# A change to a kernel

A Trainium2 kernel in raw Bass. Each change is traced through the code before it is run; then its result is given, and at the end why.

## The inputs

From the reference program:

~~~python
kernel_name = 'mk_gnn_resnorm_d4_gnn_r32_080f7c'
~~~

The reference program's inputs, by name, type and shape:

~~~text
x: float32 [50000, 160]
src: int32 [50000]
dst: int32 [50000]
edge_attr_16: float32 [50000, 16]
edge_attr_3: float32 [50000, 3]
edge_attr_4: float32 [50000, 4]
edge_attr_64: float32 [50000, 64]
edge_attr_8: float32 [50000, 8]
node_vec1: float32 [50000, 1]
L0_gnn_ln1_w0: float32 [64]
L0_gnn_ln1_b0: float32 [64]
L0_gnn_ln1_w1: float32 [32]
L0_gnn_ln2_w0: float32 [64]
L0_gnn_ln2_b0: float32 [64]
L0_gnn_ln2_w1: float32 [32]
L0_gnn_msrc_ws: float32 [64, 64]
L0_gnn_msrc_wv: float32 [32, 32]
L0_gnn_mdst_ws: float32 [64, 64]
L0_gnn_mdst_bs: float32 [64]
L0_gnn_mdst_wv: float32 [32, 32]
L0_gnn_rw1: float32 [64, 64]
L0_gnn_rb1: float32 [64]
L0_gnn_rg1: float32 [64]
L0_gnn_rbe1: float32 [64]
L0_gnn_rw2: float32 [64, 64]
L0_gnn_rb2: float32 [64]
L0_gnn_rg2: float32 [64]
L0_gnn_rbe2: float32 [64]
L0_gnn_rw3: float32 [64, 224]
L0_gnn_roff: float32 [224]
L0_gnn_lin_ws: float32 [96, 128]
L0_gnn_lin_bs: float32 [128]
L0_gnn_lin_wv: float32 [128, 32]
L0_gnn_alpha_dot: float32 [8, 8]
L0_gnn_proj_ws: float32 [64, 64]
L0_gnn_proj_bs: float32 [64]
L0_gnn_proj_wv: float32 [32, 32]
L0_gnn_f1_ws: float32 [64, 192]
L0_gnn_f1_bs: float32 [192]
L0_gnn_f1_wv: float32 [32, 64]
L0_gnn_f2_ws: float32 [128, 64]
L0_gnn_f2_bs: float32 [64]
L0_gnn_f2_wv: float32 [64, 32]
L1_gnn_Wfc1: float32 [16, 64]
L1_gnn_Wfc2: float32 [64, 192]
L1_gnn_Wsc0: float32 [64, 64]
L1_gnn_Wsc1: float32 [32, 32]
L1_gnn_Wl1_0: float32 [64, 64]
L1_gnn_Wl1_1: float32 [32, 32]
L1_gnn_Wl2_s: float32 [96, 64]
L1_gnn_Wl2_v: float32 [96, 32]
L1_gnn_Wa: float32 [96, 1]
L2_gnn_sc_w0: float32 [64, 64]
L2_gnn_sc_w1: float32 [32, 32]
L2_gnn_lin1_w0: float32 [64, 64]
L2_gnn_lin1_w1: float32 [32, 32]
L2_gnn_fc_w1: float32 [8, 64]
L2_gnn_fc_w2: float32 [64, 192]
L2_gnn_lin2_w0: float32 [96, 64]
L2_gnn_lin2_w1: float32 [96, 32]
L2_gnn_lin3_w: float32 [96, 1]
L3_gnn_lin1_ws: float32 [64, 64]
L3_gnn_lin1_wv: float32 [32, 32]
L3_gnn_fc_w1: float32 [64, 64]
L3_gnn_fc_w2: float32 [64, 224]
L3_gnn_sc_ws: float32 [64, 96]
L3_gnn_sc_wv: float32 [32, 32]
L3_gnn_lin2_ws: float32 [96, 96]
L3_gnn_lin2_wv: float32 [128, 32]
~~~

## The kernel

This version passes the check below. Parts that the changes do not touch are left out, as marked.

~~~python
from contextlib import ExitStack
import numpy as np
import concourse.bass as bass
from concourse import mybir
F32 = mybir.dt.float32
I32 = mybir.dt.int32
ALU = mybir.AluOpType
ACT = mybir.ActivationFunctionType
AX_X = mybir.AxisListType.X
P = 128
CHUNK = 512
TILES = CHUNK // P
C0, C1 = 64, 32
D = C0 + 3 * C1
XS = 4 * C0
XD = 4 * D
XW = XD + 8
# ... lines 18 to 50 left out
SCALES = [
# ... lines 52 to 71 left out
    def __init__(self, sem, unit=1, credit=2):
        self.sem, self.unit, self.count, self.credit = sem, unit, credit, credit
    def after(self, n):
        return (n + self.count) * self.unit
# ... lines 76 to 79 left out
        self.g, self.slot, self.quad, self.half, self.quarter = g, k % 2, k % 4, half, quarter
def pipeline(eng, chunks, stages):
    most = max(d for _, d in stages)
    lead = most + (-most) % 4
    rounds = (chunks - lead) // 4
    def static(t):
        for stage, d in stages:
            if 0 <= t - d < chunks:
                stage(Step(t - d, t - d, (t - d) // 2, (t - d) // 4))
    for t in range(lead):
        static(t)
    with eng.Fori(0, rounds) as i:
        for k in range(4):
            for stage, d in stages:
                c = lead + k - d
                stage(Step(i * 4 + c, c, i * 2 + c // 2, i + c // 4))
    for t in range(lead + 4 * rounds, chunks + most):
        static(t)
def ahead(g, k, chunks):
    return min(g + k, chunks) if type(g) is int else g + k
def gnn_kernel(nc, inp, out):
    chunks = inp["x"].shape[0]
    nodes = chunks * CHUNK
    tiles = chunks * TILES
    ctx = ExitStack()
    def sb(name, shape, dt=F32, own=None):
        return (own or ctx).enter_context(nc.sbuf_tensor(name, shape, dt))
    def two(name, shape, dt=F32, own=None):
        return [sb(f"{name}_{k}", shape, dt, own) for k in range(2)]
    def four(name, shape):
        return [sb(f"{name}_{k}", shape) for k in range(4)]
    def signal(name, unit=1, credit=96):
        s = Signal(ctx.enter_context(nc.semaphore(name)), unit, credit)
        signals.append(s)
        return s
    def slots(name, unit, credit=2):
        return [signal(f"{name}_{k}", unit, credit) for k in range(2)]
    def dram(name, shape, dt=F32):
        return nc.dram_tensor(name, shape, dt).ap()
    signals = []
    with ctx:
        src_table, dst_table = dram("src_table", [nodes, D]), dram("dst_table", [nodes, D])
        x_rows = [inp["x"]] + [dram(f"x_rows_{k}", [chunks, P, XW]) for k in (1, 2, 3)]
        e_rows = [None] + [dram(f"e_rows_{k}", [nodes, EROW]) for k in (1, 2, 3)]
        seg_rows = [dram(f"seg_rows_{k}", [nodes + tiles + P, SUM_COLS[k]]) for k in range(4)]
# ... lines 125 to 130 stand in the diff
        def W(name, rows=None, cols=None):
            r, c = SHAPES[name]
            r0, r1 = rows or (0, r)
# ... lines 134 to 140 stand in the diff
        dst_row = two("dst_row", [P, TILES, P], I32)
        attr = four("attr", [P, TILES, 6])
# ... lines 143 to 151 left out
        stats = four("stats", [P, 96])
        fm, bm = two("fm", [HEADS, CHUNK]), two("bm", [HEADS, CHUNK])
        psum = ctx.enter_context(nc.psum_tensor("banks", [P, 8, 512], F32))
# ... lines 155 to 165 left out
        attr_in = slots("attr_in", 16)
        idx_in = slots("idx_in", 16)
        edge_in = slots("edge_in", 48)
        rows_in, rows_b_in = slots("rows_in", 64, 0), slots("rows_b_in", 64, 0)
        pre_in, table_out, hid_in, vec_in = (slots("pre_in", 16), slots("table_out", 32),
# ... lines 171 to 176 left out
        of_quad = [len(range(k, chunks, 4)) for k in range(4)]
        of_pair = [len(range(k, chunks // 2, 2)) for k in range(2)]
        soft_in = [signal(f"soft_in_{k}", 48, 2) for k in range(4)]
        cols_in = [signal(f"cols_in_{k}", 16, 2) for k in range(2)]
# ... lines 181 to 186 stand in the diff
        e_mm, e_sb = signal("e_mm"), signal("e_sb")
        w_mm, w_sb = signal("w_mm"), signal("w_sb")
        agg_mm, agg_sb = signal("agg_mm"), signal("agg_sb")
        post_mm, res_sb = signal("post_mm"), signal("res_sb")
        mid_step, pre_step, sum_step = signal("mid_step"), signal("pre_step"), signal("sum_step")
# ... lines 192 to 196 left out
        root_sb, root2_sb = signal("root_sb"), signal("root2_sb")
        bias_sb, norm_sb = signal("bias_sb"), signal("norm_sb")
        logit_mm, logit_sb = signal("logit_mm"), signal("logit_sb")
        h1_mm, h2_mm, v1_mm, v2_mm, r1_mm, r2_mm = (signal(n) for n in ("h1_mm", "h2_mm", "v1_mm", "v2_mm", "r1_mm", "r2_mm"))
        sq1_sb, sq2_sb, all1_sb, all2_sb = signal("sq1_sb"), signal("sq2_sb"), signal("all1_sb"), signal("all2_sb")
        var1_step, var2_step, ln1_step, ln2_step = (signal("var1_step"), signal("var2_step"),
                                                    signal("ln1_step"), signal("ln2_step"))
        silu1_sb, silu2_sb = signal("silu1_sb"), signal("silu2_sb")
        leaky_step = signal("leaky_step")
# ... lines 206 to 211 stand in the diff
            def __init__(self, sig, g, per_chunk):
                self.sig, self.sem, self.n, self.per_chunk = sig, sig.sem, 0, per_chunk
                self.first = g * per_chunk
            def did(self, _):
                self.n += 1
                return self.n
            def after(self, n):
                return self.sig.after(self.first + n)
            def end(self):
                assert self.n == self.per_chunk, (self.n, self.per_chunk)
        def spread(ap, axis, shape):
            return ap.unsqueeze(axis).broadcast_to(shape)
        def each_part(of):
            return of.unsqueeze(1).unsqueeze(3).broadcast_to([P, 3, TILES, C1])
        def precompute(eng, *values):
            for v in values:
                if type(v) is not int:
                    eng.compute_val(v)
# ... lines 230 to 243 left out
        def messages(dve, chain, es, ev, w, attr6, to, with_scalar, crossed):
# ... lines 245 to 254 left out
            outer = chain.did(dve.tensor_tensor(factor, w[:, :, 64:128], es, ALU.mult).then_inc(chain.sem, 1))
# ... lines 256 to 290 left out
        def mix(pe, to, of, w_s, w_v, cols=P):
# ... lines 292 to 298 left out
        def edge_layer(layer):
# ... lines 300 to 302 left out
            steps = 10 + 4 * crossed
# ... lines 304 to 331 left out
                def _(pool):
                    def gather(s):
                        precompute(pool, idx_in[s.slot].after(s.half + 1), mid_step.after((s.g - 3) * steps))
                        pool.wait_ge(ready.sem, 1)
                        pool.wait_ge(idx_in[s.slot].sem, idx_in[s.slot].after(s.half + 1))
                        pool.wait_ge(mid_step.sem, mid_step.after((s.g - 3) * steps))
                        for t in range(TILES):
                            pool.indirect_dma_start(
                                erow[s.quad][:, t, 0:EROW], None, table,
                                bass.IndirectOffsetOnAxis(idx[s.slot][:, t:t + 1], 0),
                            ).then_inc(rows_in[s.slot].sem, 16)
                    pipeline(pool, chunks, [(gather, 0)])
# ... lines 344 to 481 left out
                def _(sp):
                    edges = table[0:nodes, :].rearrange("(c p t) k -> c p t k", p=P, t=TILES)
                    for edge, to in ((0, join_h), (P - 1, join_t)):
                        sp.dma_start(to[0:chunks], edges[:, edge]).then_inc(join_in.sem, 16)
                    sp.wait_ge(join_sum.sem, join_sum.after(1))
                    sp.dma_start(table[nodes:nodes + tiles, :].rearrange("(c t) k -> c t k", t=TILES),
                                 join_o[0:chunks]).then_inc(join_out.sem, 16)
                    sp.wait_ge(join_out.sem, join_out.after(1))
                @block.tensor
                def _(pe):
                    pe.wait_ge(join_in.sem, join_in.after(2))
                    sums = tiled(0, cols)
                    for b in range(TILES):
                        of = join_mask[0:chunks].rearrange("p a (c t) -> p a t c", t=TILES)
                        for a in range(TILES):
                            last = pe.matmul(sums[0:chunks, b, :], of[:, a, b, :], join_t[0:chunks, a, :],
                                             start=(a == 0), stop=(a == TILES - 1))
                    last.then_inc(join_mm.sem, 1)
                @block.vector
                def _(dve):
                    dve.wait_ge(join_in.sem, join_in.after(2))
                    dve.wait_ge(join_mm.sem, join_mm.after(1))
                    dve.tensor_tensor(join_o[0:chunks], tiled(0, cols)[0:chunks], join_h[0:chunks],
                                      ALU.add).then_inc(join_sum.sem, 1)
# ... lines 506 to 509 left out
        def load_nodes(sp, s, table, done, steps, pre_steps, turned=None):
# ... lines 511 to 561 left out
        def root(pool, s, at, n, done, steps, sig, later=0):
# ... lines 563 to 607 left out
        def node_layer(layer):
            table = x_rows[layer]
            sc_cols = 128 if layer < 3 else 192
            with_e = layer < 3
# ... lines 612 to 618 left out
            with nc.Block() as block:
                @block.sync
                def _(sp):
# ... lines 622 to 627 left out
                    loads = (lambda s: load_nodes(sp, s, table, sum_step, sum_steps, pre_steps, xt_mm), 0)
# ... lines 629 to 690 left out
                def _(pool):
                    pipeline(pool, chunks, [
                        (lambda s: gather_sums(pool, s, layer, sum_step, sum_steps), 0),
                        (lambda s: root(pool, s, 32, TILES, sum_step, sum_steps, root2_sb), 2)])
                @block.vector
                def _(dve):
# ... lines 697 to 742 left out
                    def combine(s):
# ... lines 744 to 784 left out
                                                            by_part(x[:, XS:XD]), ALU.add).then_inc(chain.sem, 1))
# ... lines 786 to 792 stand in the diff
            for sig in (xt_mm, xt_sb, sc_mm, root2_sb, bias_sb, norm_sb):
# ... lines 794 to 807 left out
        def node_pre():
            pre_steps, scale_steps = 2 * TILES + 4, 5
            with ExitStack() as own, nc.Block() as block:
# ... lines 811 to 813 left out
                normed, squares = two("normed", [P, XD], own=own), two("squares", [P, XD - XS], own=own)
# ... lines 815 to 872 left out
                def _(pool):
                    pipeline(pool, chunks, [
                        (lambda s: place_rows(pool, s, where, (0, 1)), 0),
                        (lambda s: root(pool, s, 32, 2 * TILES, pre_step, pre_steps, root_sb), 0)])
                    for k in range(2):
                        pool.wait_ge(placed[k].sem, placed[k].after(of_pair[k]))
# ... lines 879 to 924 left out
        def edge_logits():
            steps, leaky_steps = 2 + 7 + 4, 5
            with ExitStack() as own, nc.Block() as block:
                h1_t, h2_t = two("h1_t", [P, 2 * P], own=own), two("h2_t", [P, 2 * P], own=own)
# ... lines 929 to 938 stand in the diff
                pen = two("pen", [HEADS, CHUNK], own=own)
                lg, top = ([sb(f"{n}_{k}", [HEADS, CHUNK], own=own) for k in range(4)] for n in ("lg", "top"))
                rows_v = [sb(f"rows_v_{k}", [P, TILES, D], own=own) for k in range(4)]
                VAR, SECOND = 2 * P, 2 * P
                @block.sync
                def _(sp):
                    def load_scalars(s):
                        precompute(sp, h1_mm.after(s.g - 1))
                        sp.wait_ge(ready.sem, 1)
                        sp.wait_ge(h1_mm.sem, h1_mm.after(s.g - 1))
# ... lines 949 to 960 stand in the diff
                        sp.wait_ge(rows_in[s.slot].sem, rows_in[s.slot].after(s.half))
                        sp.wait_ge(rows_b_in[s.slot].sem, rows_b_in[s.slot].after(s.half))
                        sp.dma_start(idx[s.slot][:], inp["edge_idx"][bass.ds(s.g, 1)].rearrange("o p t -> (o p) t")) \
                            .then_inc(idx_in[s.slot].sem, 16)
                    def load_penalties(s):
                        precompute(sp, fmax_sb.after(s.g - 1))
                        sp.wait_ge(ready.sem, 1)
                        sp.wait_ge(fmax_sb.sem, fmax_sb.after(s.g - 1))
                        sp.dma_start(pen[s.slot][:], pen_dram[0, bass.ds(s.g * CHUNK, CHUNK)].partition_broadcast(HEADS)) \
                            .then_inc(pre_in[s.slot].sem, 16)
                    def store_values(s):
                        precompute(sp, leaky_step.after((s.g + 1) * leaky_steps))
                        sp.wait_ge(ready.sem, 1)
                        sp.wait_ge(leaky_step.sem, leaky_step.after((s.g + 1) * leaky_steps))
                        sp.dma_start(values_dram[bass.ds(s.g, 1)].rearrange("o p c -> (o p) c"),
                                     rows_v[s.quad][:].rearrange("p t c -> p (t c)")).then_inc(values_quad[s.quad].sem, 16)
                    def store_tops(s):
                        precompute(sp, fmax_sb.after(s.g + 1), logit_sb.after(s.g + 1))
                        sp.wait_ge(ready.sem, 1)
                        sp.wait_ge(fmax_sb.sem, fmax_sb.after(s.g + 1))
                        sp.wait_ge(logit_sb.sem, logit_sb.after(s.g + 1))
# ... lines 982 to 988 stand in the diff
                        sp.wait_ge(tops_quad[k].sem, tops_quad[k].after(of_quad[k]))
                @block.gpsimd
                def _(pool):
                    def gather(s):
                        precompute(pool, idx_in[s.slot].after(s.half + 1), mid_step.after((s.g - 1) * steps))
                        pool.wait_ge(ready.sem, 1)
                        pool.wait_ge(idx_in[s.slot].sem, idx_in[s.slot].after(s.half + 1))
                        pool.wait_ge(mid_step.sem, mid_step.after((s.g - 1) * steps))
                        for table, to, first, sig in ((src_table, work, 0, rows_in), (dst_table, y, TILES, rows_b_in)):
                            for t in range(TILES):
                                pool.indirect_dma_start(
                                    to[s.slot][:, t, :], None, table,
                                    bass.IndirectOffsetOnAxis(idx[s.slot][:, first + t:first + t + 1], 0),
# ... lines 1002 to 1008 stand in the diff
                            pool.wait_ge(ready.sem, 1)
                            pool.wait_ge(var1_step.sem, var1_step.after(s.g + 1))
# ... lines 1011 to 1021 stand in the diff
                    def spread_roots(s, of, to, sig):
                        for k in range(2):
# ... lines 1024 to 1040 stand in the diff
                        precompute(pe, hid_in[s.slot].after(s.half + 1), sq1_sb.after(s.g), var1_step.after(s.g))
                        pe.wait_ge(ready.sem, 1)
                        pe.wait_ge(hid_in[s.slot].sem, hid_in[s.slot].after(s.half + 1))
                        pe.wait_ge(sq1_sb.sem, sq1_sb.after(s.g))
# ... lines 1045 to 1055 stand in the diff
                        pe.wait_ge(ready.sem, 1)
                        pe.wait_ge(done.sem, done.after(s.g + 1))
# ... lines 1058 to 1061 left out
                    def messages_t(s):
                        pe.wait_ge(mid_step.sem, mid_step.after((s.g + 1) * steps))
# ... lines 1064 to 1101 left out
                def _(act):
                    def roots_all(s, at, to, mm, sig, root_n):
                        precompute(act, root_sb.after(root_n), mm.after(s.g))
                        act.wait_ge(ready.sem, 1)
                        act.wait_ge(root_sb.sem, root_sb.after(root_n))
                        act.wait_ge(mm.sem, mm.after(s.g))
                        act.activation(to[:, :].rearrange("p (t c) -> p t c", t=TILES),
                                       spread(stats[s.slot][:, at:at + 4], 2, [P, TILES, 64]), ACT.Copy).then_inc(sig.sem, 1)
                    def squares(s, at, bias, mm, h, to, sig, norm, n, var):
                        act.wait_ge(mm.sem, mm.after(s.g + 1))
                        act.wait_ge(norm.sem, norm.after((s.g - 1) * n))
                        act.wait_ge(var.sem, var.after(s.g))
                        ps, b = psum[:, at, 0:2 * P], W("ln", cols=(bias, bias + 1))
                        act.activation(h[s.slot][:, :], ps, ACT.Identity, bias=b)
                        act.activation(to[:, :], ps, ACT.Square, bias=b).then_inc(sig.sem, 1)
                    def silu(s, of, to, gain, norm, n, used, k, sig):
                        act.wait_ge(norm.sem, norm.after((s.g + 1) * n))
                        act.wait_ge(used.sem, used.after(s.g * k))
                        act.activation(to[:, :], of[:, :], ACT.Silu, scale=W("ln", cols=(gain, gain + 1)),
                                       bias=W("ln", cols=(gain + 1, gain + 2))).then_inc(sig.sem, 1)
# ... lines 1122 to 1127 left out
                    def values(s, r):
                        if r == 0:
                            act.wait_ge(values_quad[s.quad].sem, values_quad[s.quad].after(s.quarter))
                            act.wait_ge(leaky_step.sem, leaky_step.after((s.g - 1) * leaky_steps))
# ... lines 1132 to 1137 left out
                    def logits(s):
                        act.wait_ge(logit_mm.sem, logit_mm.after(s.g + 1))
# ... lines 1140 to 1150 stand in the diff
                @block.vector
                def _(dve):
                    def var1(s):
                        dve.wait_ge(v1_mm.sem, v1_mm.after(s.g + 1))
# ... lines 1155 to 1193 stand in the diff
                        dve.wait_ge(rows_in[s.slot].sem, rows_in[s.slot].after(s.half + 1))
                        dve.wait_ge(rows_b_in[s.slot].sem, rows_b_in[s.slot].after(s.half + 1))
                        dve.wait_ge(w_sb.sem, w_sb.after(2 * s.g + 2))
                        dve.wait_ge(agg_mm.sem, agg_mm.after(3 * (s.g - 1)))
                        e = e_ext[s.slot]
# ... lines 1199 to 1205 stand in the diff
                                 radial[s.slot], unit[s.quad],
                                 (mid[s.slot], None, mv[:, :, :, 0:32], mv[:, :, :, 32:64]), False, True)
                        chain.end()
                    def leaky(s):
# ... lines 1210 to 1212 left out
                        dve.wait_ge(logit_mm.sem, logit_mm.after(s.g - 1))
# ... lines 1214 to 1216 left out
                        k = chain.did(dve.tensor_tensor(leaky_x[:], leaky_x[:], spread(W("adot"), 1, [P, TILES, C0]), ALU.mult).then_inc(chain.sem, 1))
                        dve.wait_ge(chain.sem, chain.after(k))
                        chain.did(dve.tensor_reduce(lg_rows[s.slot][:], leaky_x[:].rearrange("p t (h k) -> p (t h) k", k=8),
                                                    AX_X, ALU.add).then_inc(chain.sem, 1))
# ... lines 1221 to 1230 left out
                    def weights(s, r):
                        dve.wait_ge(w_mm.sem, w_mm.after(2 * s.g + r + 1))
                        dve.tensor_tensor(radial[s.slot][:, 2 * r:2 * r + 2, :],
                                          psum[:, 7, 0:448].rearrange("p (t c) -> p t c", t=2),
                                          spread(W("offsets"), 1, [P, 2, 224]), ALU.add).then_inc(w_sb.sem, 1)
                    def running_max(s):
                        dve.wait_ge(logit_sb.sem, logit_sb.after(s.g + 1))
                        dve.wait_ge(fmax_sb.sem, fmax_sb.after(s.g))
                        dve.wait_ge(pre_in[s.slot].sem, pre_in[s.slot].after(s.half + 1))
                        dve.wait_ge(tops_quad[s.quad].sem, tops_quad[s.quad].after(s.quarter))
                        dve.tensor_tensor_scan(top[s.quad][:], pen[s.slot][:], lg[s.quad][:],
                                               top[(s.quad + 3) % 4][:, CHUNK - 1:CHUNK], ALU.add, ALU.max) \
                            .then_inc(fmax_sb.sem, 1)
# ... lines 1244 to 1246 left out
                    pipeline(dve, chunks, [
                        (ln2, 3), (ln1, 1), (message, 4), (var1, 0), (var2, 2),
# ... lines 1249 to 1262 stand in the diff
                ex, bx = two("differences", [HEADS, CHUNK], own=own), two("exponentials", [HEADS, CHUNK], own=own)
                tops, pen = ([sb(f"{n}_{k}", shape, own=own) for k in range(4)]
# ... lines 1265 to 1300 left out
                def _(pool):
                    pipeline(pool, chunks, [(lambda s: place_rows(pool, s, where, (2, 3)), 0)])
                    for k in range(2):
                        pool.wait_ge(placed[k].sem, placed[k].after(of_pair[k]))
# ... lines 1305 to 1382 left out
        def node_first():
# ... lines 1384 to 1387 left out
            with ExitStack() as own, nc.Block() as block:
                shares, scaled = two("shares", [P, XD], own=own), two("scaled", [P, XD], own=own)
                squares, base = two("squares_1", [P, XD - XS], own=own), [sb(f"base_{k}", [P, XW], own=own) for k in range(4)]
# ... lines 1391 to 1395 left out
                def _(sp):
                    pipeline(sp, chunks, [
                        (lambda s: load_nodes(sp, s, x_rows[0], mid_step, x1_steps, den_steps), 0),
                        (lambda s: store_nodes(sp, s, x_rows[1]), 6), (lambda s: store_e(sp, s, 1), 7)])
                    for k in range(4):
                        sp.wait_ge(node_out[k].sem, node_out[k].after(of_quad[k]))
                    for k in range(2):
                        sp.wait_ge(ets_out[k].sem, ets_out[k].after(chunks // 2))
# ... lines 1404 to 1502 left out
                def _(pool):
                    pipeline(pool, chunks, [
                        (lambda s: gather_sums(pool, s, 0, mid_step, x1_steps), 0),
                        (lambda s: root(pool, s, v_at, 2 * TILES, mid_step, x1_steps, root_sb), 2),
                        (lambda s: root(pool, s, 32, TILES, sum_step, sum_steps, root2_sb, 1), 4)])
# ... lines 1508 to 1621 left out
                           (hidden_step, hidden_steps), (sum_step, sum_steps)):
                sig.passed(n * chunks)
# ... lines 1624 to 1631 stand in the diff
                cols, cols_next = at_setup("cols", [P, tiles], I32), at_setup("cols_next", [P, tiles], I32)
                prev, cur = at_setup("prev", [P, pen_cols], I32), at_setup("cur", [P, pen_cols], I32)
# ... lines 1634 to 1637 left out
                first_all, last_all = at_setup("first_all", [P, tiles], I32), at_setup("last_all", [P, tiles], I32)
                carried, farther = at_setup("carried", [P, tiles]), at_setup("farther", [P, tiles])
# ... lines 1640 to 1645 stand in the diff
                    for k in range(parts):
                        r = slice(k * P // parts, (k + 1) * P // parts)
                        pool.dma_start(w_all[r], inp["weights"][r]).then_inc(weights_in[k % 2].sem, 16)
                @block.sync
                def _(sp):
                    for to, of in (
# ... lines 1652 to 1655 left out
                            (last_all[:], inp["tile_last_prev_row"][0, 0:tiles].partition_broadcast(P)),
                            (edge_row[:], inp["edge_row"]), (join_row[:], inp["join_row"][0, 0:tiles].partition_broadcast(P)),
# ... lines 1658 to 1670 stand in the diff
                        pe.wait_ge(weights_in[k].sem, weights_in[k].after(1))
                    pe.wait_ge(setup_step.sem, setup_step.after(folded_after))
                    for k, (norm, weights, bias, cols) in enumerate(folds):
                        for a in range(0, cols, 256):
                            to = psum[:, (k + a // 256), 0:256]
                            pe.matmul(to, W("sum_rows"), W(bias, cols=(a, a + 256)), start=True, stop=False)
                            pe.matmul(to, W(norm, cols=(0, P)), W(weights, cols=(a, a + 256)), start=False, stop=True) \
                                .then_inc(setup_mm.sem, 1)
                    pe.matmul(psum[:, 5, 0:2], W("in_block"), W("ln", cols=(0, 2)), start=True, stop=True).then_inc(setup_mm.sem, 1)
                @block.vector
                def _(dve):
# ... lines 1682 to 1707 left out
                    k = chain.did(dve.tensor_tensor(carried[:], carried[:], farther[:], ALU.mult).then_inc(chain.sem, 1))
                    dve.wait_ge(chain.sem, chain.after(k))
# ... lines 1710 to 1715 stand in the diff
                        spread(last[r], 2, [chunks, TILES, tiles]), ALU.is_equal).then_inc(chain.sem, 1))
# ... lines 1717 to 1723 left out
                    for k, name in enumerate(("w1", "w2")):
                        m = mean[:, k:k + 1]
                        k = chain.did(dve.tensor_reduce(m, W(name), AX_X, ALU.add).then_inc(chain.sem, 1))
# ... lines 1727 to 1755 left out
            def _(dve):
                for sig in signals:
                    if sig.credit:
                        dve.sem_inc(sig.sem, sig.credit * sig.unit)
# ... lines 1760 to 1768 left out
        for layer in (1, 2, 3):
# ... lines 1770 to 1772 left out
def kernel(**inputs):
# ... lines 1774 to 1778 left out
    inp = {name: nc.dram_tensor(f"in_{name}", a.shape, mybir.dt.from_np(a.dtype), kind="ExternalInput").ap()
# ... lines 1780 to 1785 left out
def layout(inputs):
# ... lines 1787 to 1789 left out
    chunks, tiles = nodes // CHUNK, nodes // P
# ... lines 1791 to 1795 left out
    before = np.append(np.int32(-1), dst[:-1])
    tail = np.zeros(P - 1, dst.dtype)
    first, last = dst[::P], dst[P - 1::P]
    vec, sh = rows(i["edge_attr_3"]), rows(i["edge_attr_4"])
# ... lines 1800 to 1807 left out
    ones = np.ones((nodes, 1), np.float32)
    t = np.arange(tiles)
    triangle = (t[:, None] < t[None, :]).astype(np.float32)
    arrays = {
# ... lines 1812 to 1821 left out
        "triangle": triangle.reshape(chunks, TILES, tiles),
        "edge_row": (t // TILES * CHUNK + t % TILES + TILES * np.arange(P)[:, None]).astype(np.int32),
# ... lines 1824 to 1830 stand in the diff
        "weights": pack_weights(i),
    }
    return {k: np.ascontiguousarray(a) for k, a in arrays.items()}
def pack_weights(i):
# ... lines 1835 to 1837 left out
    def norm(w0, b0, w1):
        return np.concatenate([np.diag(np.tile(w0, 2)), np.tile(w0, 2)[:, None], np.tile(b0, 2)[:, None],
# ... lines 1840 to 1867 left out
    def layer_weights(layer, e_s, e_v, fc1, fc2, post_s, post_v, sc_s, sc_v):
# ... lines 1869 to 1873 left out
        outer, vec = post_v[0:64], post_v[64:96]
# ... lines 1875 to 1913 left out
~~~

## The check

Each version is built for the chip and then run in the instruction-level simulator with its race detector on. The run must end, and the outputs must be finite and agree with the reference within bounds. A version can fail by a data race, a semaphore race, a deadlock, NaN or inf, wrong values, a read of memory that it has not written, or a refusal by the build. The simulator fills memory that was never written with NaN and refuses most reads of bytes that still belong to an earlier tile.

## Change 1, to the kernel above

~~~diff
--- before.py
+++ after.py
@@ -125,6 +125,7 @@
         place_dram = dram("place_dram", [P, chunks * 2 * TILES], I32)
         row_of_dram = dram("row_of_dram", [nodes, 1], I32)
         pen_dram = dram("pen_dram", [1, nodes + P])
+        unit_dram = dram("unit_dram", [P, tiles * 6])
         values_dram = dram("values_dram", [chunks, P, TILES * D])
         tops_dram = dram("tops_dram", [HEADS, 2, nodes])
         w_all = sb("w_all", [P, WCOLS])
@@ -134,7 +135,7 @@
             c0, c1 = cols or (0, c)
             return w_all[r0:r1, OFFSETS[name] + c0:OFFSETS[name] + c1]
         ident = W("ident")
-        power = sb("power", [P, 3 * TILES])
+        power = sb("power", [P, 2 * TILES])
         half_pi = sb("half_pi", [P, 1])
         join_mask = sb("join_mask", [P, TILES, tiles])
         idx = two("edge_idx", [P, 2 * TILES], I32)
@@ -181,6 +182,7 @@
         soft_values = [signal(f"soft_values_{k}", 16, 2) for k in range(4)]
         pre_quad = [signal(f"pre_quad_{k}", 16, 2) for k in range(4)]
         values_quad = [signal(f"values_quad_{k}", 16, 2) for k in range(4)]
+        units_quad = [signal(f"units_quad_{k}", 16, 2) for k in range(4)]
         tops_quad = [signal(f"tops_quad_{k}", 32, 2) for k in range(4)]
         xt_mm, xt_sb = signal("xt_mm"), signal("xt_sb")
         hid_mm, hid_sb = signal("hid_mm"), signal("hid_sb")
@@ -206,6 +208,7 @@
         val_mm, val_sb, fmax_sb = signal("val_mm"), signal("val_sb"), signal("fmax_sb")
         setup_in, setup_step = signal("setup_in", 16, 1), signal("setup_step", 1, 1)
         setup_mm, setup_out = signal("setup_mm", 1, 1), signal("setup_out", 16, 1)
+        units_in, length_sb = signal("units_in", 16, 1), signal("length_sb", 1, 1)
         join_in, join_mm = signal("join_in", 16, 1), signal("join_mm", 1, 1)
         join_sum, join_out = signal("join_sum", 1, 1), signal("join_out", 16, 1)
         class Chain:
@@ -786,7 +789,7 @@
                         dve.wait_ge(chain.sem, chain.after(k))
                         final_sums(dve, s, chain, x[:, XD:] if with_e else None)
                         chain.end()
-                    if with_e:
+                    if layer == 2:
                         pipeline(dve, chunks, [(before, 0), (lambda s: final_bias(dve, s), 2), (combine, 1)])
                     else:
                         pipeline(dve, chunks, [(combine, 1), (lambda s: final_bias(dve, s), 2), (before, 0)])
@@ -929,10 +932,9 @@
                 sq_1, sq_2, all_1, all_2, x_1, x_2, u_1, u_2 = (
                     sb(n, [P, 2 * P], own=own)
                     for n in ("sq_1", "sq_2", "all_1", "all_2", "x_1", "x_2", "u_1", "u_2"))
-                vec_sq = two("vec_sq", [P, TILES, 3], own=own)
                 e_ext = two("e_ext", [P, TILES, C0 + 5 * C1], own=own)
                 mid, mid_t = two("mid", [P, TILES, 97 + 2 * P], own=own), sb("mid_t", [P, 3, CHUNK], own=own)
-                unit = [sb(f"unit_{k}", [P, TILES, 6], own=own) for k in range(4)]
+                unit = attr
                 products, outer_v = two("products", [P, TILES, P], own=own), sb("outer_v", [P, TILES, 3, C1], own=own)
                 alpha, alpha_th = two("alpha", [P, TILES, C0], own=own), two("alpha_th", [P, TILES, C0], own=own)
                 leaky_x, lg_rows = sb("leaky_x", [P, TILES, C0], own=own), two("lg_rows", [P, TILES * HEADS], own=own)
@@ -949,12 +951,11 @@
                         sp.dma_start(scal_e[s.slot][:], inp["scal_e3"][bass.ds(s.g, 1)].rearrange("o f e -> (o f) e")) \
                             .then_inc(hid_in[s.slot].sem, 16)
                     def load_vectors(s):
-                        precompute(sp, ln2_step.after((s.g - 3) * 2), var2_step.after((s.g - 1) * 4))
+                        precompute(sp, leaky_step.after((s.g - 3) * leaky_steps))
                         sp.wait_ge(ready.sem, 1)
-                        sp.wait_ge(ln2_step.sem, ln2_step.after((s.g - 3) * 2))
-                        sp.wait_ge(var2_step.sem, var2_step.after((s.g - 1) * 4))
-                        sp.dma_start(attr[s.quad][:], inp["vec"][bass.ds(s.g * CHUNK, CHUNK), :]
-                                     .rearrange("(t p) c -> p t c", p=P)).then_inc(attr_in[s.slot].sem, 16)
+                        sp.wait_ge(leaky_step.sem, leaky_step.after((s.g - 3) * leaky_steps))
+                        sp.dma_start(unit[s.quad][:].rearrange("p t c -> p (t c)"), unit_dram[:, bass.ds(s.g * 6 * TILES, 6 * TILES)]) \
+                            .then_inc(units_quad[s.quad].sem, 16)
                     def load_indices(s):
                         precompute(sp, rows_in[s.slot].after(s.half), rows_b_in[s.slot].after(s.half))
                         sp.wait_ge(ready.sem, 1)
@@ -982,7 +983,7 @@
                         for k, what in enumerate((lg, top)):
                             sp.dma_start(tops_dram[:, k, bass.ds(s.g * CHUNK, CHUNK)], what[s.quad][:]) \
                                 .then_inc(tops_quad[s.quad].sem, 16)
-                    pipeline(sp, chunks, [(load_scalars, 0), (load_vectors, 1), (load_indices, 2), (load_penalties, 6),
+                    pipeline(sp, chunks, [(load_scalars, 0), (load_indices, 2), (load_vectors, 3), (load_penalties, 6),
                                           (store_values, 8), (store_tops, 9)])
                     for k in range(4):
                         sp.wait_ge(values_quad[k].sem, values_quad[k].after(of_quad[k]))
@@ -1002,7 +1003,7 @@
                                 ).then_inc(sig[s.slot].sem, 16)
                     def roots(s, a, b):
                         st = stats[s.slot]
-                        pool.tensor_tensor(st[:, 12 + a:12 + b], st[:, a:b], power[:, a - 32:b - 32], ALU.pow).then_inc(root_sb.sem, 1)
+                        pool.tensor_tensor(st[:, 8 + a:8 + b], st[:, a:b], power[:, a - 32:b - 32], ALU.pow).then_inc(root_sb.sem, 1)
                     def root_first(s):
                         if type(s.g) is int and s.g < 2:
                             precompute(pool, var1_step.after(s.g + 1))
@@ -1011,11 +1012,11 @@
                             roots(s, 32, 36)
                     def root(s):
                         both = type(s.g) is not int or s.g + 2 < chunks
-                        precompute(pool, var1_step.after(ahead(s.g, 3, chunks)), var2_step.after((s.g + 1) * 4))
+                        precompute(pool, var1_step.after(ahead(s.g, 3, chunks)), var2_step.after(s.g + 1))
                         pool.wait_ge(ready.sem, 1)
                         pool.wait_ge(var1_step.sem, var1_step.after(ahead(s.g, 3, chunks)))
-                        pool.wait_ge(var2_step.sem, var2_step.after((s.g + 1) * 4))
-                        roots(s, 32 if both else 36, 44)
+                        pool.wait_ge(var2_step.sem, var2_step.after(s.g + 1))
+                        roots(s, 32 if both else 36, 40)
                     pipeline(pool, chunks, [(gather, 3), (root_first, 0), (root, 2)])
                 @block.tensor
                 def _(pe):
@@ -1024,17 +1025,17 @@
                             last = pe.transpose(psum[:, 6, to + k * P:to + (k + 1) * P], of[:, k * P:(k + 1) * P], ident)
                         last.then_inc(sig.sem, 1)
                     def r1(s):
-                        precompute(pe, all1_sb.after(s.g + 1), ln1_step.after(s.g), ln2_step.after((s.g - 2) * 2))
+                        precompute(pe, all1_sb.after(s.g + 1), ln1_step.after(s.g), ln2_step.after(s.g - 2))
                         pe.wait_ge(ready.sem, 1)
                         pe.wait_ge(all1_sb.sem, all1_sb.after(s.g + 1))
                         pe.wait_ge(ln1_step.sem, ln1_step.after(s.g))
-                        pe.wait_ge(ln2_step.sem, ln2_step.after((s.g - 2) * 2))
+                        pe.wait_ge(ln2_step.sem, ln2_step.after(s.g - 2))
                         spread_roots(s, all_1, 0, r1_mm)
                     def r2(s):
-                        precompute(pe, all2_sb.after(s.g + 1), ln2_step.after(s.g * 2), ln1_step.after(ahead(s.g, 2, chunks)))
+                        precompute(pe, all2_sb.after(s.g + 1), ln2_step.after(s.g), ln1_step.after(ahead(s.g, 2, chunks)))
                         pe.wait_ge(ready.sem, 1)
                         pe.wait_ge(all2_sb.sem, all2_sb.after(s.g + 1))
-                        pe.wait_ge(ln2_step.sem, ln2_step.after(s.g * 2))
+                        pe.wait_ge(ln2_step.sem, ln2_step.after(s.g))
                         pe.wait_ge(ln1_step.sem, ln1_step.after(ahead(s.g, 2, chunks)))
                         spread_roots(s, all_2, SECOND, r2_mm)
                     def h1(s):
@@ -1045,11 +1046,11 @@
                         pe.wait_ge(var1_step.sem, var1_step.after(s.g))
                         pe.matmul(psum[:, 4, 0:2 * P], W("w1"), scal_e[s.slot][:, :], start=True, stop=True).then_inc(h1_mm.sem, 1)
                     def h2(s):
-                        precompute(pe, silu1_sb.after(s.g + 1), sq2_sb.after(s.g), var2_step.after(s.g * 4))
+                        precompute(pe, silu1_sb.after(s.g + 1), sq2_sb.after(s.g), var2_step.after(s.g))
                         pe.wait_ge(ready.sem, 1)
                         pe.wait_ge(silu1_sb.sem, silu1_sb.after(s.g + 1))
                         pe.wait_ge(sq2_sb.sem, sq2_sb.after(s.g))
-                        pe.wait_ge(var2_step.sem, var2_step.after(s.g * 4))
+                        pe.wait_ge(var2_step.sem, var2_step.after(s.g))
                         pe.matmul(psum[:, 5, 0:2 * P], W("w2"), u_1[:, :], start=True, stop=True).then_inc(h2_mm.sem, 1)
                     def variance(s, of, at, done, sig):
                         precompute(pe, done.after(s.g + 1))
@@ -1140,11 +1141,11 @@
                         act.wait_ge(tops_quad[s.quad].sem, tops_quad[s.quad].after(s.quarter))
                         act.activation(lg[s.quad][:], bank(2, HEADS), ACT.Copy).then_inc(logit_sb.sem, 1)
                     pipeline(act, chunks, [
-                        (lambda s: roots_all(s, 48, all_2, r2_mm, all2_sb, s.g + 3), 3),
-                        (lambda s: roots_all(s, 44, all_1, r1_mm, all1_sb, s.g + 1), 1),
+                        (lambda s: roots_all(s, 44, all_2, r2_mm, all2_sb, s.g + 3), 3),
+                        (lambda s: roots_all(s, 40, all_1, r1_mm, all1_sb, s.g + 1), 1),
                         (lambda s: squares(s, 4, 0, h1_mm, h1_t, sq_1, sq1_sb, ln1_step, 1, v1_mm), 0),
-                        (lambda s: squares(s, 5, 1, h2_mm, h2_t, sq_2, sq2_sb, ln2_step, 2, v2_mm), 2),
-                        (lambda s: silu(s, x_2, u_2, 4, ln2_step, 2, w_mm, 2, silu2_sb), 3),
+                        (lambda s: squares(s, 5, 1, h2_mm, h2_t, sq_2, sq2_sb, ln2_step, 1, v2_mm), 2),
+                        (lambda s: silu(s, x_2, u_2, 4, ln2_step, 1, w_mm, 2, silu2_sb), 3),
                         (lambda s: silu(s, x_1, u_1, 2, ln1_step, 1, h2_mm, 1, silu1_sb), 1),
                         (logits, 7), (messages_t, 5),
                         (lambda s: values(s, 0), 5), (lambda s: values(s, 1), 5)])
@@ -1155,39 +1156,20 @@
                         dve.wait_ge(all1_sb.sem, all1_sb.after(s.g - 1))
                         dve.tensor_scalar(stats[s.slot][:, 32:36], psum[:, 4, VAR:VAR + 4], 1e-5, None, ALU.add).then_inc(var1_step.sem, 1)
                     def var2(s):
-                        chain = Chain(var2_step, s.g, 4)
-                        dve.wait_ge(chain.sem, chain.after(0))
-                        st, v = stats[s.slot], attr[s.quad][:, :, 1:4]
-                        dve.wait_ge(attr_in[s.slot].sem, attr_in[s.slot].after(s.half + 1))
                         dve.wait_ge(v2_mm.sem, v2_mm.after(s.g + 1))
                         dve.wait_ge(all2_sb.sem, all2_sb.after(s.g - 1))
-                        a = chain.did(dve.tensor_tensor(vec_sq[s.slot][:], v, v, ALU.mult).then_inc(chain.sem, 1))
-                        chain.did(dve.tensor_scalar(st[:, 36:40], psum[:, 5, VAR:VAR + 4], 1e-5, None, ALU.add).then_inc(chain.sem, 1))
-                        dve.wait_ge(chain.sem, chain.after(a))
-                        a = chain.did(dve.tensor_reduce(st[:, 56:60], vec_sq[s.slot][:], AX_X, ALU.add).then_inc(chain.sem, 1))
-                        dve.wait_ge(chain.sem, chain.after(a))
-                        chain.did(dve.tensor_scalar(st[:, 40:44], st[:, 56:60], 1e-12, None, ALU.add).then_inc(chain.sem, 1))
-                        chain.end()
+                        dve.tensor_scalar(stats[s.slot][:, 36:40], psum[:, 5, VAR:VAR + 4], 1e-5, None, ALU.add).then_inc(var2_step.sem, 1)
                     def ln1(s):
                         dve.wait_ge(r1_mm.sem, r1_mm.after(s.g + 1))
                         dve.wait_ge(sq1_sb.sem, sq1_sb.after(s.g + 1))
                         dve.wait_ge(silu1_sb.sem, silu1_sb.after(s.g))
                         dve.tensor_tensor(x_1[:, :], h1_t[s.slot][:, :], psum[:, 6, 0:2 * P], ALU.mult).then_inc(ln1_step.sem, 1)
                     def ln2(s):
-                        chain = Chain(ln2_step, s.g, 2)
-                        dve.wait_ge(chain.sem, chain.after(0))
                         dve.wait_ge(r2_mm.sem, r2_mm.after(s.g + 1))
                         dve.wait_ge(r1_mm.sem, r1_mm.after(ahead(s.g, 3, chunks)))
                         dve.wait_ge(sq2_sb.sem, sq2_sb.after(s.g + 1))
                         dve.wait_ge(silu2_sb.sem, silu2_sb.after(s.g))
-                        dve.wait_ge(root_sb.sem, root_sb.after(s.g + 3))
-                        dve.wait_ge(leaky_step.sem, leaky_step.after((s.g - 3) * leaky_steps))
-                        dve.wait_ge(var2_step.sem, var2_step.after((s.g + 1) * 4))
-                        chain.did(dve.tensor_tensor(x_2[:, :], h2_t[s.slot][:, :], psum[:, 6, SECOND:SECOND + 2 * P], ALU.mult).then_inc(chain.sem, 1))
-                        chain.did(dve.tensor_tensor(
-                            unit[s.quad][:, :, 1:6], attr[s.quad][:, :, 1:6],
-                            spread(stats[s.slot][:, 52:56], 2, [P, TILES, 5]), ALU.mult).then_inc(chain.sem, 1))
-                        chain.end()
+                        dve.tensor_tensor(x_2[:, :], h2_t[s.slot][:, :], psum[:, 6, SECOND:SECOND + 2 * P], ALU.mult).then_inc(ln2_step.sem, 1)
                     def message(s):
                         chain = Chain(mid_step, s.g, steps)
                         dve.wait_ge(chain.sem, chain.after(0))
@@ -1199,7 +1181,7 @@
                         chain.did(dve.tensor_tensor(e[:, :, 0:D], work[s.slot][:], y[s.slot][:], ALU.add).then_inc(chain.sem, 1))
                         k = chain.did(dve.tensor_tensor(e[:, :, D:], work[s.slot][:, :, C0:C0 + 64],
                                                         y[s.slot][:, :, C0:C0 + 64], ALU.add).then_inc(chain.sem, 1))
-                        dve.wait_ge(ln2_step.sem, ln2_step.after((s.g + 1) * 2))
+                        dve.wait_ge(units_quad[s.quad].sem, units_quad[s.quad].after(s.quarter + 1))
                         dve.wait_ge(chain.sem, chain.after(k))
                         mv = mid[s.slot][:, :, 161:353].rearrange("p t (i c) -> p t i c", i=3)
                         messages(dve, chain, e[:, :, 0:C0], e[:, :, C0:].rearrange("p t (i c) -> p t i c", i=5),
@@ -1249,14 +1231,14 @@
                         (lambda s: weights(s, 0), 3), (leaky, 6), (lambda s: weights(s, 1), 3), (running_max, 7)])
             root_sb.passed(2 + chunks)
             for sig in (h1_mm, h2_mm, v1_mm, v2_mm, r1_mm, r2_mm, sq1_sb, sq2_sb, all1_sb, all2_sb, silu1_sb, silu2_sb,
-                        logit_mm, logit_sb, fmax_sb, var1_step, ln1_step):
+                        logit_mm, logit_sb, fmax_sb, var1_step, ln1_step, var2_step, ln2_step):
                 sig.passed(chunks)
             for sig, n in ((w_mm, 2), (w_sb, 2), (val_mm, 2), (val_sb, 2), (agg_mm, 3), (agg_sb, 3),
-                           (mid_step, steps), (var2_step, 4), (ln2_step, 2), (leaky_step, leaky_steps)):
+                           (mid_step, steps), (leaky_step, leaky_steps)):
                 sig.passed(n * chunks)
-            for sig in (*idx_in, *hid_in, *attr_in, *pre_in, *rows_in, *rows_b_in):
+            for sig in (*idx_in, *hid_in, *pre_in, *rows_in, *rows_b_in):
                 sig.passed(chunks // 2)
-            for sig, n in (*zip(values_quad, of_quad), *zip(tops_quad, of_quad)):
+            for sig, n in (*zip(values_quad, of_quad), *zip(tops_quad, of_quad), *zip(units_quad, of_quad)):
                 sig.passed(n)
         def edge_softmax():
             with ExitStack() as own, nc.Block() as block:
@@ -1624,8 +1606,8 @@
         def setup():
             pen_cols = tiles + 1
             folds = (("norm1", "sd_s", "sd_b", 256), ("norm2", "f1", "f1_b", 768))
-            loads, stores_after = 11, 11
-            folded_after = 13 + len(SCALES) + 6 + 6
+            loads, stores_after, units_after = 11, 11, 20
+            folded_after = 22 + len(SCALES) + 6 + 6
             with ExitStack() as own, nc.Block() as block:
                 def at_setup(name, shape, dt=F32):
                     return sb(name, shape, dt, own)
@@ -1640,6 +1622,8 @@
                 place = at_setup("place", [P, chunks, 2 * TILES], I32)
                 joined, nothing = at_setup("joined", [P, TILES, tiles]), at_setup("nothing", [P, AGG])
                 mean = at_setup("mean", [P, 2])
+                vec, vec_sq = at_setup("vec", [P, tiles, 6]), at_setup("vec_sq", [P, tiles, 3])
+                length, inverse, error = (at_setup(n, [P, tiles]) for n in ("length", "inverse", "error"))
                 @block.gpsimd
                 def _(pool):
                     parts = 2 * TILES
@@ -1658,13 +1642,20 @@
                             (join_mask[0:chunks], inp["triangle"]),
                             (row_of_dram.rearrange("(a b) o -> a (b o)", b=CHUNK), inp["empty_row"])):
                         sp.dma_start(to, of).then_inc(setup_in.sem, 16)
+                    sp.dma_start(vec[:], inp["vec"]).then_inc(units_in.sem, 16)
                     sp.wait_ge(setup_step.sem, setup_step.after(stores_after))
                     sp.dma_start(place_dram, place[:].rearrange("p c t -> p (c t)")).then_inc(setup_out.sem, 16)
                     sp.dma_start(pen_dram.rearrange("o (p m) -> (o p) m", m=pen_cols), drop[:]).then_inc(setup_out.sem, 16)
                     for table, width in zip(seg_rows, SUM_COLS):
                         sp.dma_start(table[nodes + tiles:, :], nothing[:, 0:width]).then_inc(setup_out.sem, 16)
+                    sp.wait_ge(setup_step.sem, setup_step.after(units_after))
+                    sp.dma_start(unit_dram, vec[:].rearrange("p t c -> p (t c)")).then_inc(setup_out.sem, 16)
                     sp.wait_ge(setup_in.sem, setup_in.after(loads))
-                    sp.wait_ge(setup_out.sem, setup_out.after(6))
+                    sp.wait_ge(setup_out.sem, setup_out.after(7))
+                @block.scalar
+                def _(act):
+                    act.wait_ge(setup_step.sem, setup_step.after(stores_after + 3))
+                    act.activation(error[:], length[:], ACT.Sqrt).then_inc(length_sb.sem, 1)
                 @block.tensor
                 def _(pe):
                     for k in range(2):
@@ -1710,6 +1701,25 @@
                     assert chain.did(dve.tensor_tensor(
                         place[:, :, TILES:], carried[:].rearrange(by_chunk, t=TILES),
                         edge_row[:].rearrange(by_chunk, t=TILES), ALU.add).then_inc(chain.sem, 1)) == stores_after
+                    dve.wait_ge(units_in.sem, units_in.after(1))
+                    k = chain.did(dve.tensor_tensor(vec_sq[:], vec[:, :, 1:4], vec[:, :, 1:4], ALU.mult).then_inc(chain.sem, 1))
+                    dve.wait_ge(chain.sem, chain.after(k))
+                    k = chain.did(dve.tensor_reduce(length[:], vec_sq[:], AX_X, ALU.add).then_inc(chain.sem, 1))
+                    dve.wait_ge(chain.sem, chain.after(k))
+                    k = chain.did(dve.tensor_scalar(length[:], length[:], 1e-12, None, ALU.add).then_inc(chain.sem, 1))
+                    dve.wait_ge(length_sb.sem, length_sb.after(1))
+                    k = chain.did(dve.reciprocal(inverse[:], error[:]).then_inc(chain.sem, 1))
+                    dve.wait_ge(chain.sem, chain.after(k))
+                    k = chain.did(dve.tensor_tensor(error[:], inverse[:], inverse[:], ALU.mult).then_inc(chain.sem, 1))
+                    dve.wait_ge(chain.sem, chain.after(k))
+                    k = chain.did(dve.tensor_tensor(error[:], error[:], length[:], ALU.mult).then_inc(chain.sem, 1))
+                    dve.wait_ge(chain.sem, chain.after(k))
+                    k = chain.did(dve.tensor_scalar(error[:], error[:], -0.5, 1.5, ALU.mult, ALU.add).then_inc(chain.sem, 1))
+                    dve.wait_ge(chain.sem, chain.after(k))
+                    k = chain.did(dve.tensor_tensor(inverse[:], inverse[:], error[:], ALU.mult).then_inc(chain.sem, 1))
+                    dve.wait_ge(chain.sem, chain.after(k))
+                    assert chain.did(dve.tensor_tensor(vec[:, :, 1:], vec[:, :, 1:], spread(inverse[:], 2, [P, tiles, 5]), ALU.mult)
+                                     .then_inc(chain.sem, 1)) == units_after
                     r = slice(0, chunks)
                     k = chain.did(dve.tensor_tensor(
                         joined[r], spread(first_all[r], 1, [chunks, TILES, tiles]),
@@ -1824,7 +1834,7 @@
         "join_row": (nodes + t[None]).astype(np.int32),
         "empty_row": (nodes + tiles + np.arange(nodes) % P).astype(np.int32).reshape(-1, CHUNK),
         "attr4": np.concatenate([sh, sh[:, 1:3]], 1),
-        "vec": np.concatenate([ones, vec, vec[:, 0:2]], 1),
+        "vec": np.concatenate([ones, vec, vec[:, 0:2]], 1).reshape(tiles, P, 6).transpose(1, 0, 2),
         "scal_e1": in_pairs(rows(i["edge_attr_16"])),
         "scal_e2": in_pairs(rows(i["edge_attr_8"])),
         "scal_e3": in_pairs(rows(i["edge_attr_64"])),
~~~

### Trace

**Step 1. The diff, hunk by hunk.**
- New DRAM `unit_dram [P, tiles*6]`.
- `power` shrinks from 12 to 8 columns.
- New `units_quad` (four, unit 16, credit 2), `units_in` and `length_sb`.
- `node_layer`: layer 1 moves to the DVE order combine, final_bias, before.
- `edge_logits`: `vec_sq` and the private `unit` go; `unit = attr`.
- `load_vectors` reads `unit_dram`, at delay 3, under a `leaky_step` wait.
- `roots`: output offset 12 becomes 8; `root` covers 32:40; `var2_step` and `ln2_step` become one step per chunk in `r1`, `r2`, `h2`, `squares`, `silu`.
- `var2` and `ln2` lose the vector work; `message` waits on `units_quad`.
- `passed` totals change.
- `setup`: a vector load, nine DVE steps, one ACT Sqrt, one store; constants shift.
- The host layout of `"vec"` becomes `[P, tiles, 6]`.

**Step 2. Setup step numbers.** The `place` step asserts 11. The added steps are: square 12, reduce 13, add 1e-12 14, reciprocal 15, square 16, times length 17, affine 18, inverse 19, scale 20. `units_after` is 20, so the assert holds. ACT waits for `stores_after + 3` = 14, the step that finishes `length`. Nine steps precede the join mask, so 13 becoming 22 in `folded_after` agrees. Where the setup `chain` is made is left out, so its closing count cannot be checked from print.

**Step 3. Setup hazards.** Does step 15 read `error` too early? It waits `length_sb.after(1)`, which the Sqrt raises on completion. Step 16 overwrites `error`, which the reciprocal read; a wait on step 15 stands between. Step 17 reads `length`, finished at 14; ACT had waited for 14 and DVE for ACT. Steps 16 to 20 each wait for the one before. `vec` is first read after `units_in.after(1)`, which covers its one DMA of 16. The Trainium skill's page on VectorE says the pipeline drain does not make a same-engine read-after-write safe; here every such pair carries a wait.

**Step 4. Values.** With L = |v|² + 1e-12 and y = 1/sqrt(L), the steps give y·(1.5 − 0.5·y²·L), one Newton step on the loose Sqrt. A zero vector gives L = 1e-12 and y near 1e6, finite. Columns 1:6 are scaled and column 0 stays one, as `spread(inverse[:], 2, [P, tiles, 5])` shows. The old path scaled the same five columns.

**Step 5. The store.** SP waits for step 20, then stores `vec`. `setup_out` gets place 1, pen 1, four tables and units 1, total 7, matching `after(7)`. The vector load uses `units_in`, so `loads` stays 11. SP waits all seven before leaving setup.

**Step 6. Layout.** Host row t·128 + p goes to `[p, t]`. Chunk g takes columns 24g to 24g+23, tiles 4g to 4g+3. The old load took `(t p) c -> p t c` from row 512g: the same edges. Source and destination are both `[128, 24]`.

**Step 7. Reuse of `attr` as `unit`.** Chunk 4 writes quad 0, read by message(0). `load_vectors(4)` waits `leaky_step.after(5)`, all five steps of leaky(0). Is message(0) finished by then? Leaky follows the values, the values need `messages_t`, and that waits `mid_step.after((s.g + 1) * steps)`. Leaky's own first waits are left out, but the same bound guarded the old write of `unit` in `ln2`, and message(0) precedes leaky(0) on strict-FIFO DVE. The write is covered. For chunks 0 to 3 the bound is at or below the credit 96.

**Step 8. `units_quad` counts.** Chunk 0: message waits (0+1+2)·16 = 48; the credit gives 32 and the DMA 16. Chunk 4: 64, after its second DMA. Two DMAs of one quad cannot overlap, because the second waits leaky of the first. The loop's `quarter` is i + c // 4, consistent with `quad`. The last chunk's DMA is awaited by its message. `passed(of_quad)` fits; `attr_in`, no longer raised here, is dropped.

**Step 9. Does the SP wait stall the pipeline?** At SP trip t, `load_vectors(t-3)` waits leaky(t-7), at DVE trip t-1. DVE trip t-1 needs scalars t-1 (SP trip t-1), indices t-5 (SP trip t-3), units t-5 (SP trip t-2), penalties t-8 (SP trip t-2). ACT's values(t-7) needs stored values t-11, at SP trip t-3; logits(t-8) needs stored tops t-12, also t-3. All stand earlier on SP, so no cycle appears.

**Step 10. Stats columns.** var1 writes 32:36, var2 36:40, roots 40:44 and 44:48; ACT reads 40 for `all_1` and 44 for `all_2`. `power` is indexed 0:8. root(g) overwrites 40:44, last read by all_1(g): it waits var1(g+2), which waited `all1_sb.after(g+1)`. For 44:48, var2(g) waited all_2(g-2). The counts g+1 and g+3 on `root_sb` still fit two first roots plus one per chunk.

**Step 11. Removed waits.** `ln2` loses `root_sb`, `leaky_step`, `var2_step` and `chain.after(0)`; these guarded `unit` and stats 52:56. It still waits `r2_mm`, `r1_mm`, `sq2_sb` and `silu2_sb(g-1)` for `x_2`. Bank 6: r1(g+3) waits `ln2_step.after(g+1)`, that is ln2(g), and ln2(g) waits r1(g+2); PE and DVE do not meet there. Bank 5: h2(g) waits var2(g-1) at count g. `var2` loses only the `attr_in` wait and its chain. `silu` and `squares` use n = 1.

**Step 12. Node layer 1.** Could combine(t-1) ahead of before(t) block? Layer 3 already runs this order, but layer 1 has the `with_e` work, and the waits of `before` and `combine` are mostly left out. Combine works on the older chunk, whose `before` ran one trip earlier, so the order is the more natural one; nothing printed makes the older chunk need the newer.

**Step 13. Space.** `edge_logits` shrinks. Setup grows by 12·tiles·4 bytes per partition; the total cannot be formed from print.

**Step 14. Weighing.** The riskiest new access is the DMA into `unit[s.quad]`, closed by `leaky_step.after((s.g - 3) * leaky_steps)` before it and `units_quad` after it. The residual risk is the layer-1 reorder and setup space. No fault is found; the forecast is a pass.

Verdict before the run: it passes the check (chance of passing: 82 in 100).

### Result

The version passed the check. It also gave the right result on a Trainium2 chip.

## Why change 1 passed

A near version failed with a semaphore race:

~~~text
SemaphoreRace: SP (I-1606) increments semaphore 101:attr_in_0 from 48 to 64 and is not ordered after DVE (I-4575)'s wait for it >= 48, which can be met by SP (I-1586) (incremented it to 48) and also by this update: on hardware the wait may pass after either.
~~~

From that version to this one:

~~~diff
--- before.py
+++ after.py
@@ -183,4 +183,5 @@
         pre_quad = [signal(f"pre_quad_{k}", 16, 2) for k in range(4)]
         values_quad = [signal(f"values_quad_{k}", 16, 2) for k in range(4)]
+        units_quad = [signal(f"units_quad_{k}", 16, 2) for k in range(4)]
         tops_quad = [signal(f"tops_quad_{k}", 32, 2) for k in range(4)]
         xt_mm, xt_sb = signal("xt_mm"), signal("xt_sb")
@@ -955,5 +956,5 @@
                         sp.wait_ge(leaky_step.sem, leaky_step.after((s.g - 3) * leaky_steps))
                         sp.dma_start(unit[s.quad][:].rearrange("p t c -> p (t c)"), unit_dram[:, bass.ds(s.g * 6 * TILES, 6 * TILES)]) \
-                            .then_inc(attr_in[s.slot].sem, 16)
+                            .then_inc(units_quad[s.quad].sem, 16)
                     def load_indices(s):
                         precompute(sp, rows_in[s.slot].after(s.half), rows_b_in[s.slot].after(s.half))
@@ -1181,5 +1182,5 @@
                         k = chain.did(dve.tensor_tensor(e[:, :, D:], work[s.slot][:, :, C0:C0 + 64],
                                                         y[s.slot][:, :, C0:C0 + 64], ALU.add).then_inc(chain.sem, 1))
-                        dve.wait_ge(attr_in[s.slot].sem, attr_in[s.slot].after(s.half + 1))
+                        dve.wait_ge(units_quad[s.quad].sem, units_quad[s.quad].after(s.quarter + 1))
                         dve.wait_ge(chain.sem, chain.after(k))
                         mv = mid[s.slot][:, :, 161:353].rearrange("p t (i c) -> p t i c", i=3)
@@ -1236,7 +1237,7 @@
                            (mid_step, steps), (leaky_step, leaky_steps)):
                 sig.passed(n * chunks)
-            for sig in (*idx_in, *hid_in, *attr_in, *pre_in, *rows_in, *rows_b_in):
+            for sig in (*idx_in, *hid_in, *pre_in, *rows_in, *rows_b_in):
                 sig.passed(chunks // 2)
-            for sig, n in (*zip(values_quad, of_quad), *zip(tops_quad, of_quad)):
+            for sig, n in (*zip(values_quad, of_quad), *zip(tops_quad, of_quad), *zip(units_quad, of_quad)):
                 sig.passed(n)
         def edge_softmax():
~~~

`load_vectors` could most easily have broken in the semaphore that its DMA raises. For chunk g it waits `leaky_step.after((s.g - 3) * leaky_steps)`, so leaky is finished only through chunk g−4. That bound matches four semaphores. Chunk 4 is the next to raise `units_quad[0]`, and it waits for leaky(0), which comes after message(0) and its wait for 48 (count 1 plus credit 2, times 16).

The near version raised `attr_in[s.slot]`, where chunk 2 follows chunk 0. For chunk 2 the bound is `leaky_step.after(-5)`, 91, already met by the credit of 96. Its DMA therefore takes `attr_in_0` from 48 to 64 with nothing ordering it after message(0)'s wait for 48 or after the increments which that wait counted. The values match the message's; that I-1586 is chunk 0's load, I-1606 chunk 2's and I-4575 message(0)'s wait is likely.

The deciding rule is in the message: an increment that could also meet a wait must be ordered after that wait, or after the increments that the wait counted. The Trainium skill's DMA page gives the chip's reason: a DMA's 16 increments arrive separately, so two DMAs in flight on one semaphore can fill the count before the first has landed. It asks for one semaphore per in-flight slot. The overwriting of the four buffers was guarded by the same `leaky_step` wait in both versions; that wait alone covers a semaphore raised again at distance four, as with four semaphores, but not at distance two.

The trace in hindsight. Steps 7 and 8 decided it: the leaky bound covers reuse at distance four, and step 8 adds that a quad's second DMA waits for leaky of the first, which is why the message's race is absent here. Recounted, 48, 64, the credit of 96, the nine setup steps and the seven stores all hold.



Step 7's path from message(0) to leaky(0) rested partly on left-out waits, step 12 on the unprinted waits of `before` and `combine`, and steps 2 and 13 on an unprinted setup chain and space total. The build and the simulator run settle these doubts for the simulator; the chip run shows a right result, not the absence of every race.

To carry over. When a load moves to a different reuse wait, check that the chunk distance this wait covers is no greater than the distance at which its completion semaphore is raised again, not only the distance at which the buffer is reused, unless the new raise is otherwise ordered after the earlier wait or after the increments which that wait counted.
